# A change to a kernel

A Trainium2 kernel in Tile for eight cores. Each change is traced through the code before it is run; then its result is given, and at the end why.

## The reference

~~~python
import numpy as np
import jax
import jax.numpy as jnp
def _softmax(x, axis=-1):
    return jax.nn.softmax(x, axis=axis)
def _gelu(x):
    return jax.nn.gelu(x, approximate=True)
def _silu(x):
    return jax.nn.silu(x)
def _sigmoid(x):
    return jax.nn.sigmoid(x)
def _layernorm(x, axis=-1, eps=1e-05):
    m = jnp.mean(x, axis=axis, keepdims=True)
    v = jnp.var(x, axis=axis, keepdims=True)
    return (x - m) / jnp.sqrt(v + eps)
def _scatter_add(tgt, idx, src, axis=0):
    return tgt.at[idx].add(src)
def _segment_sum(src, seg, n):
    return jax.ops.segment_sum(src, seg, n)
kernel_name = 'mk_cond_resid_d2_seqx_r8_08b205'
def setup_float32(seed: int=0):
    np.random.seed(seed)
    _w = jnp.asarray
    def _rec_inputs():
        import jax
        import jax.numpy as jnp
        _rk = jax.random.key(0)
        x = -0.0003929 + 0.9999 * jax.random.normal(jax.random.fold_in(_rk, 1), (128, 32, 256), jnp.float32)
        _lenS = 32 - jax.random.randint(jax.random.fold_in(_rk, 7), (128,), 0, max(1, 32 // 4) + 1, jnp.int32)
        _lenS2 = 32 - jax.random.randint(jax.random.fold_in(_rk, 8), (128,), 0, max(1, 32 // 4) + 1, jnp.int32)
        cond_2048 = 0.00782532 + 1.00527 * jax.random.normal(jax.random.fold_in(_rk, 11), (128, 256), jnp.float32)
        return (x, cond_2048)
    x, cond_2048 = _rec_inputs()
    def _L0_cond_setup():
        import jax, jax.numpy as jnp
        import numpy as np
        HEADS = 16
        EPS = 1e-06
        def _rms_norm(x, g):
            xf = x.astype(jnp.float32)
            y = xf * jax.lax.rsqrt(jnp.mean(xf * xf, axis=-1, keepdims=True) + EPS)
            return y.astype(x.dtype) * g
        key = jax.random.key(0)
        ks = jax.random.split(key, 6)
        b, n, dim, emb_dim = (4, 256, 256, 256)
        d_head = dim // HEADS
        return {'x': jax.random.normal(ks[0], (b, n, dim), jnp.float32), 'emb': jax.random.normal(ks[1], (b, 1, emb_dim), jnp.float32), 'W_emb': jax.random.normal(ks[2], (emb_dim, 2 * dim), jnp.float32) * emb_dim ** (-0.5), 'b_emb': jnp.zeros((2 * dim,), jnp.float32), 'g_norm': jnp.ones((dim,), jnp.float32), 'W_qkv': jax.random.normal(ks[3], (dim, 3 * dim), jnp.float32) * dim ** (-0.5), 'g_q': jnp.ones((d_head,), jnp.float32), 'g_k': jnp.ones((d_head,), jnp.float32), 'W_out': jax.random.normal(ks[4], (dim, dim), jnp.float32) * dim ** (-0.5)}
    _L0_cond_all = _L0_cond_setup()
    _L0_cond_in = {k: v for k, v in _L0_cond_all.items() if k in ('W_emb', 'b_emb', 'g_norm', 'W_qkv', 'g_q', 'g_k', 'W_out')}
    del _L0_cond_all
    def _L1_cond_setup():
        import jax, jax.numpy as jnp
        import numpy as np
        B, T, D = (16, 128, 256)
        key = jax.random.key(0)
        k0, k1, k2, k3 = jax.random.split(key, 4)
        scale = 1.0 / np.sqrt(D)
        return {'initial_state': jax.random.normal(k0, (B, D), jnp.float32), 'inputs': jax.random.normal(k1, (B, T, D), jnp.float32), 'W_ih': jax.random.normal(k2, (D, 3 * D), jnp.float32) * scale, 'W_hh': jax.random.normal(k3, (D, 3 * D), jnp.float32) * scale, 'b_ih': jnp.zeros((3 * D,), jnp.float32), 'b_hh': jnp.zeros((3 * D,), jnp.float32)}
    _L1_cond_all = _L1_cond_setup()
    _L1_cond_in = {k: v for k, v in _L1_cond_all.items() if k in ('W_ih', 'W_hh', 'b_ih', 'b_hh')}
    del _L1_cond_all
    return {'x': x, 'cond_2048': cond_2048, 'L0_cond_W_emb': _L0_cond_in['W_emb'], 'L0_cond_b_emb': _L0_cond_in['b_emb'], 'L0_cond_g_norm': _L0_cond_in['g_norm'], 'L0_cond_W_qkv': _L0_cond_in['W_qkv'], 'L0_cond_g_q': _L0_cond_in['g_q'], 'L0_cond_g_k': _L0_cond_in['g_k'], 'L0_cond_W_out': _L0_cond_in['W_out'], 'L1_cond_W_ih': _L1_cond_in['W_ih'], 'L1_cond_W_hh': _L1_cond_in['W_hh'], 'L1_cond_b_ih': _L1_cond_in['b_ih'], 'L1_cond_b_hh': _L1_cond_in['b_hh']}
def reference_float32(x, cond_2048, L0_cond_W_emb, L0_cond_b_emb, L0_cond_g_norm, L0_cond_W_qkv, L0_cond_g_q, L0_cond_g_k, L0_cond_W_out, L1_cond_W_ih, L1_cond_W_hh, L1_cond_b_ih, L1_cond_b_hh):
    import jax
    import jax.numpy as jnp
    def _L0_cond_ref(x, emb, W_emb, b_emb, g_norm, W_qkv, g_q, g_k, W_out):
        import jax, jax.numpy as jnp
        import numpy as np
        HEADS = 16
        EPS = 1e-06
        def _rms_norm(x, g):
            xf = x.astype(jnp.float32)
            y = xf * jax.lax.rsqrt(jnp.mean(xf * xf, axis=-1, keepdims=True) + EPS)
            return y.astype(x.dtype) * g
        b, n, dim = x.shape
        h = HEADS
        d = dim // h
        scale_shift = emb @ W_emb + b_emb
        scale, shift = jnp.split(scale_shift, 2, axis=-1)
        xn = _rms_norm(x, g_norm) * (1.0 + scale) + shift
        qkv = xn @ W_qkv
        qkv = qkv.reshape(b, n, 3, h, d)
        q, k, v = jnp.moveaxis(qkv, 2, 0)
        q = jnp.swapaxes(q, 1, 2)
        k = jnp.swapaxes(k, 1, 2)
        v = jnp.swapaxes(v, 1, 2)
        q = _rms_norm(q, g_q)
        k = _rms_norm(k, g_k)
        logits = jnp.einsum('bhqd,bhkd->bhqk', q, k) * d ** (-0.5)
        attn = jax.nn.softmax(logits, axis=-1)
        o = jnp.einsum('bhqk,bhkd->bhqd', attn, v)
        o = jnp.swapaxes(o, 1, 2).reshape(b, n, dim)
        return o + o @ W_out
    def _L1_cond_ref(initial_state, inputs, W_ih, W_hh, b_ih, b_hh):
        import jax, jax.numpy as jnp
        import numpy as np
        B, T, D = (16, 128, 256)
        def cell(h, x):
            gi = x @ W_ih + b_ih
            gh = h @ W_hh + b_hh
            i_r, i_z, i_n = jnp.split(gi, 3, axis=-1)
            h_r, h_z, h_n = jnp.split(gh, 3, axis=-1)
            r = jax.nn.sigmoid(i_r + h_r)
            z = jax.nn.sigmoid(i_z + h_z)
            n = jnp.tanh(i_n + r * h_n)
            h_new = (1.0 - z) * n + z * h
            return (h_new, h_new)
        xs = jnp.swapaxes(inputs, 0, 1)
        _, hs = jax.lax.scan(cell, initial_state, xs)
        return jnp.swapaxes(hs, 0, 1)
    x = x + _L0_cond_ref(x, cond_2048[:, None, :], L0_cond_W_emb, L0_cond_b_emb, L0_cond_g_norm, L0_cond_W_qkv, L0_cond_g_q, L0_cond_g_k, L0_cond_W_out)
    x = x + _L1_cond_ref(cond_2048, x, L1_cond_W_ih, L1_cond_W_hh, L1_cond_b_ih, L1_cond_b_hh)
    return x
_drawn_inputs = setup_float32
def setup_float32(seed=0):
    import zlib
    import numpy as np
    out = dict(_drawn_inputs(seed))
    spreads = {'L0_cond_b_emb': (0.0, 0.1),
     'L0_cond_g_norm': (1.0, 0.2),
     'L0_cond_g_q': (1.0, 0.2),
     'L0_cond_g_k': (1.0, 0.2),
     'L1_cond_b_ih': (0.0, 0.318),
     'L1_cond_b_hh': (0.0, 0.46)}
    factors = {}
    for name, (base, spread) in spreads.items():
        noise = np.random.default_rng([zlib.crc32(name.encode()), seed]).standard_normal(out[name].shape)
        drawn = base * np.exp(spread * noise) if base else spread * noise
        out[name] = jnp.asarray(drawn.astype(out[name].dtype))
    for name, factor in factors.items():
        out[name] = (out[name] * factor).astype(out[name].dtype)
    return out
def setup_inputs():
    return {k: jnp.asarray(v).astype(jnp.bfloat16) for k, v in setup_float32(0).items()}
def reference(**inputs):
    out = reference_float32(**{k: v.astype(jnp.float32) for k, v in inputs.items()})
    return jax.tree.map(lambda v: v.astype(jnp.bfloat16), out)
~~~

## The kernel

This version passes the check below.

~~~python
import concourse.bass as bass
import concourse.tile as tile
from concourse import mybir
from concourse.masks import make_identity
BF = mybir.dt.bfloat16
F32 = mybir.dt.float32
AF = mybir.ActivationFunctionType
OP = mybir.AluOpType
ET = mybir.EngineType
AX = mybir.AxisListType
def input_shard_spec():
    sh = ("core_a", "core_b", "hbm")
    return {"x": (sh, None, None), "cond_2048": (sh, None)}
class Plan:
    HOP = {"P": 0.25, "A": 0.17, "D": 0.15, "L": 0.15, "X": 0.0}
    def __init__(self):
        self.ops, self.lastw, self.readers, self.pebank, self.bankrd, self.bonus = [], {}, {}, {}, {}, 0.0
    def at(self, name, t):
        self.op("X", 0.0, None, w=[name], start=t)
    def op(self, eng, dur, fn, r=(), w=(), b=(), start=0.0):
        i = len(self.ops)
        deps = set()
        for x in r:
            deps.add(self.lastw[x])
            self.readers.setdefault(x, set()).add(i)
        for x in w:
            deps |= self.readers.pop(x, set())
            if x in self.lastw:
                deps.add(self.lastw[x])
            self.lastw[x] = i
        for x in b:
            if x in self.pebank:
                deps.add(self.pebank[x])
            if eng == "P":
                deps |= self.bankrd.pop(x, set())
                self.pebank[x] = i
            else:
                self.bankrd.setdefault(x, set()).add(i)
        deps.discard(i)
        self.ops.append((eng, dur, fn, deps, tuple(b), start, self.bonus))
    def run(self, warm):
        n = len(self.ops)
        succ = [[] for _ in range(n)]
        for i, o in enumerate(self.ops):
            for d in o[3]:
                succ[d].append(i)
        tail = [0.0] * n
        for i in reversed(range(n)):
            o = self.ops[i]
            tail[i] = o[1] + max([tail[k] + (0.12 if self.ops[k][0] == o[0] and o[0] != "P" else 0.0 if self.ops[k][0] == o[0] else self.HOP[o[0]]) for k in succ[i]], default=0.0)
        tail = [tail[i] + self.ops[i][6] for i in range(n)]
        free, end = {}, [None] * n
        pe_end, rd_end = {}, {}
        left = [len(o[3]) for o in self.ops]
        ready = [i for i in range(n) if not left[i]]
        order = []
        while ready:
            best = None
            for i in ready:
                eng, dur, fn, deps, b, start, _ = self.ops[i]
                t = start
                for d in deps:
                    e2 = self.ops[d][0]
                    t = max(t, end[d] + (self.HOP[e2] if e2 != eng else 0.0 if eng == "P" else 0.12))
                for x in b:
                    t = max(t, (rd_end if eng == "P" else pe_end).get(x, 0.0) + 0.1)
                f = free.get(eng, 0.0) if eng != "X" else 0.0
                t0 = max(t, f)
                key = (t0, -tail[i])
                if best is None or t0 < best[0] - 1e-9 or (t0 <= best[0] + 1e-9 and -tail[i] < best[1]):
                    best = (t0, -tail[i], i)
            t0, _, i = best
            eng = self.ops[i][0]
            cand = i
            for k in ready:
                if self.ops[k][0] != eng or k == i:
                    continue
                o = self.ops[k]
                t = max(o[5], free.get(eng, 0.0))
                for d in o[3]:
                    e2 = self.ops[d][0]
                    t = max(t, end[d] + (self.HOP[e2] if e2 != eng else 0.0 if eng == "P" else 0.12))
                for x in o[4]:
                    t = max(t, (rd_end if eng == "P" else pe_end).get(x, 0.0) + 0.1)
                if t < t0 + 0.5 * self.ops[i][1] and tail[k] > tail[cand] and tail[k] - tail[i] > t - t0:
                    cand, tc_ = k, t
            if cand != i:
                i, t0 = cand, tc_
            eng, dur, fn, deps, b, start, _ = self.ops[i]
            if eng == "P" and t0 - free.get("P", t0) > 0.2:
                warm(free["P"], t0 - free["P"])
            end[i] = t0 + dur
            if eng != "X":
                free[eng] = end[i]
            for x in b:
                m = pe_end if eng == "P" else rd_end
                m[x] = max(m.get(x, 0.0), end[i] + (0.15 if eng == "P" else 0.0))
            if fn:
                fn()
            ready.remove(i)
            for k in succ[i]:
                left[k] -= 1
                if not left[k]:
                    ready.append(k)
def kernel(tc, ins, outs):
    nc = tc.nc
    out = outs[0]
    V_, A_, P_, T_ = nc.vector, nc.scalar, nc.gpsimd, nc.tensor
    def row(ap, n):
        return ap.rearrange("(o n) -> o n", o=1)
    def mm(o, l, r, start, stop=True):
        return T_.matmul(o, lhsT=l, rhs=r, start=start, stop=stop, skip_group_check=True)
    with tc.sbuf_pool(name="sb", bufs=1) as sb, tc.psum_pool(name="ps", bufs=1) as psp, \
            tc.manual_schedule(engines={ET.PE, ET.Activation, ET.DVE, ET.Pool}):
        PS = psp.tile([128, 8, 512], F32, name="PS")
        x_sb = sb.tile([128, 4, 256], BF, name="x_sb")
        cond = sb.tile([16, 256], BF, name="cond")
        wemb = sb.tile([128, 2, 512], BF, name="wemb")
        wqkv = sb.tile([128, 2, 768], BF, name="wqkv")
        wout = sb.tile([128, 2, 256], BF, name="wout")
        wih = sb.tile([128, 2, 768], BF, name="wih")
        whh = sb.tile([128, 2, 768], BF, name="whh")
        bemb = sb.tile([1, 512], BF, name="bemb")
        gn = sb.tile([1, 256], BF, name="gn")
        gqk = sb.tile([1, 2, 16], BF, name="gqk")
        bias2 = sb.tile([128, 768], BF, name="bias2")
        V_.memset(bias2[:], 0.0)
        xin = ins["x"][:, :, :].rearrange("(j g) t c -> (g t) j c", j=4)
        kp = lambda n: ins[n][:, :].rearrange("(k p) n -> p k n", p=128)
        nc.sync.dma_start(out=x_sb[:, 0:2], in_=xin[:, 0:2])
        nc.scalar.dma_start(out=x_sb[:, 2:4], in_=xin[:, 2:4])
        A_.preload_act_table_set("natural_log_exp_and_others")
        nc.sync.dma_start(out=cond[:], in_=ins["cond_2048"][:, :])
        nc.sync.dma_start(out=wemb[:], in_=kp("L0_cond_W_emb"))
        nc.sync.dma_start(out=wqkv[:], in_=kp("L0_cond_W_qkv"))
        ident = sb.tile([128, 128], BF, name="ident")
        make_identity(nc, ident[:])
        P_.dma_start(out=bemb[:], in_=row(ins["L0_cond_b_emb"][:], 512))
        P_.dma_start(out=gn[:], in_=row(ins["L0_cond_g_norm"][:], 256))
        mask8 = sb.tile([128, 8], BF, name="mask8")
        P_.memset(mask8[:], 1.0)
        P_.affine_select(out=mask8[:], in_=mask8[:], pattern=[[-16, 8]], compare_op=OP.is_ge, fill=0.0, base=0, channel_multiplier=1)
        P_.affine_select(out=mask8[:], in_=mask8[:], pattern=[[16, 8]], compare_op=OP.is_ge, fill=0.0, base=15, channel_multiplier=-1)
        P_.dma_start(out=gqk[:, 0], in_=row(ins["L0_cond_g_q"][:], 16))
        P_.dma_start(out=gqk[:, 1], in_=row(ins["L0_cond_g_k"][:], 16))
        P_.dma_start(out=bias2[0:1, :], in_=row(ins["L1_cond_b_ih"][:], 768))
        P_.dma_start(out=bias2[1:2, :], in_=row(ins["L1_cond_b_hh"][:], 768))
        wo = ins["L0_cond_W_out"][:, :].rearrange("(a k s d) n -> k s a d n", a=4, k=2, s=2)
        for k in range(2):
            for s in range(2):
                nc.sync.dma_start(out=wout[64 * s:64 * s + 64, k], in_=wo[k, s])
        nc.sync.dma_start(out=wih[:], in_=kp("L1_cond_W_ih"))
        nc.sync.dma_start(out=whh[:], in_=kp("L1_cond_W_hh"))
        ones = sb.tile([128, 512], BF, name="ones")
        V_.memset(ones[:], 1.0)
        eps = sb.tile([128, 1], F32, name="eps")
        V_.memset(eps[:], 1e-6)
        selc = sb.tile([2, 3], BF, name="selc")
        V_.memset(selc[:], 0.5)
        V_.memset(selc[:, 0:1], 1.0)
        V_.memset(selc[0:1, 1:2], 1.0)
        V_.memset(selc[0:1, 2:3], 0.0)
        seln = sb.tile([128, 128], BF, name="seln")
        V_.memset(seln[:], 0.0)
        V_.memset(seln[0:2], 0.5)
        V_.memset(seln[0:1], 1.0)
        bl = sb.tile([128, 2, 4, 32], BF, name="bl")
        V_.memset(bl[:], 0.0)
        trz = sb.tile([128, 32, 2], F32, name="trz")
        P_.memset(trz[:], 0.0)
        def warm(n, cols=128):
            for _ in range(n):
                mm(PS[:, 7, 512 - cols:512], ones[:, 0:128], ones[:, 0:cols], False)
        mm(PS[:, 7, :], ones[:, 0:128], ones[:], True)
        warm(7, 512)
        identh = sb.tile([128, 128], BF, name="identh")
        ident2 = sb.tile([128, 128], BF, name="ident2")
        ident4 = sb.tile([128, 128], BF, name="ident4")
        E32 = sb.tile([128, 2, 128], BF, name="E32")
        mc = sb.tile([128, 4], F32, name="mc")
        osum = sb.tile([128, 4, 16], BF, name="osum")
        perm = sb.tile([128, 2, 256], BF, name="perm")
        wa = sb.tile([128, 2, 768], BF, name="wa")
        G = sb.tile([128, 2, 16], BF, name="G")
        SH = sb.tile([128, 2, 128], BF, name="SH")
        condT = sb.tile([128, 2, 16], BF, name="condT")
        kcol = sb.tile([128, 1], F32, name="kcol")
        cols = sb.tile([128, 4], F32, name="cols")
        gqx = sb.tile([1, 2, 8, 16], BF, name="gqx")
        S = sb.tile([128, 2, 33, 16], BF, name="S")
        Bm = [sb.tile([128, 2, 16], BF, name=f"Bm{i}") for i in range(2)]
        Am = [sb.tile([128, 2, 16], BF, name=f"Am{i}") for i in range(2)]
        tz = [sb.tile([128, 32], F32, name=f"tz{i}") for i in range(2)]
        xr = sb.tile([128, 2, 2, 256], BF, name="xr")
        lns = sb.tile([128, 256], F32, name="lns")
        rsb = sb.tile([128, 256], F32, name="rsb")
        mask64 = sb.tile([128, 8, 8], BF, name="mask64")
        xf = sb.tile([128, 2, 2, 256], BF, name="xf")
        oneh = sb.tile([128, 16, 32], BF, name="oneh")
        SHW = sb.tile([128, 512], BF, name="SHW")
        vc = sb.tile([128, 16, 64], BF, name="vc")
        vbd = sb.tile([128, 64, 4, 16], BF, name="vbd")
        qbd = [sb.tile([128, 2, 16, 8, 8], BF, name=f"qbd{i}") for i in range(4)]
        kqs = [sb.tile([128, 2, 256], BF, name=f"kqs{i}") for i in range(4)]
        qn = [sb.tile([128, 2, 256], BF, name=f"qn{i}") for i in range(2)]
        sq = [sb.tile([128, 2, 256], BF, name=f"sq{i}") for i in range(4)]
        kh = [sb.tile([128, 512], BF, name=f"kh{i}") for i in range(2)]
        lnr = [sb.tile([128, 256], F32, name=f"lnr{i}") for i in range(4)]
        rT = [sb.tile([128, 256], BF, name=f"rT{i}") for i in range(4)]
        ssq = sb.tile([128, 4], F32, name="ssq")
        rr = sb.tile([128, 4], F32, name="rr")
        junk = [sb.tile([128, 256], BF, name=f"junk{i}") for i in range(4)]
        dg = [sb.tile([128, 128], BF, name=f"dg{i}") for i in range(4)]
        pes = [sb.tile([128, 16, 32], BF, name=f"pe{i}") for i in range(4)]
        pts = [sb.tile([128, 16, 32], BF, name=f"pt{i}") for i in range(4)]
        oTs = [sb.tile([128, 256], BF, name=f"oT{i}") for i in range(4)]
        sms = [sb.tile([128, 16], F32, name=f"sm{i}") for i in range(4)]
        nms = [sb.tile([128, 16], BF, name=f"nm{i}") for i in range(4)]
        x2T = sb.tile([128, 2, 32, 16], BF, name="x2T")
        bcol = sb.tile([128, 6, 3], F32, name="bcol")
        gir = [sb.tile([128, 8, 2, 16], BF, name=f"gir{i}") for i in range(2)]
        giz = [sb.tile([128, 8, 2, 16], BF, name=f"giz{i}") for i in range(2)]
        gin = [sb.tile([128, 8, 2, 16, 2], BF, name=f"gin{i}") for i in range(2)]
        every = sb.tile([128, 6, 8, 256], BF, name="every")
        stage = sb.tile([128, 6, 256], BF, name="stage")
        V_.memset(SH[:], 0.0)
        pl = Plan()
        phase = [0, 0]
        op = pl.op
        for name, t in (("x", 11.7), ("cond", 12.0), ("wemb", 13.6), ("wqkv", 14.8), ("wout", 15.6), ("wih", 17.0), ("gqk", 15.0), ("bias2", 15.3), ("whh", 18.2)):
            pl.at(name, t)
        pm = PS[:, 3]
        def consts():
            V_.tensor_scalar_mul(identh[:], ident[:], -0.5)
            V_.tensor_scalar_mul(ident2[:], ident[:], 2.0)
            V_.tensor_scalar_mul(ident4[:], ident[:], 4.0)
        def masks():
            V_.tensor_reduce(mc[:], mask8[:].rearrange("p (a s) -> p a s", s=2), op=OP.add, axis=AX.X)
            V_.tensor_copy(osum[:], mc[:].unsqueeze(2).to_broadcast([128, 4, 16]))
            V_.tensor_copy(mask64[:], mask8[:].unsqueeze(2).to_broadcast([128, 8, 8]))
        def bl_of():
            for i in range(2):
                V_.tensor_copy(bl[:, i, :, 8 * i:8 * i + 8], mask8[:].unsqueeze(1).to_broadcast([128, 4, 8]))
        pl.at("mask8", 11.0)
        pl.at("start", 10.4)
        pl.bonus = 3.0
        op("D", 0.16, bl_of, ["mask8"], ["bl"])
        op("D", 0.335, lambda: V_.tensor_copy(oneh[:], ident[:, 0:16].unsqueeze(2).to_broadcast([128, 16, 32])), ["mask8"], ["oneh"])
        op("D", 0.17, lambda: V_.tensor_copy(E32[:].rearrange("p i (h d) -> p (i h) d", d=16), ident[:, 0:16].unsqueeze(2).to_broadcast([128, 16, 16])), ["mask8"], ["E32"])
        op("D", 0.45, masks, ["mask8"], ["masks"])
        pl.bonus = 0.0
        for i in range(4):
            op("D", 0.55, lambda i=i: V_.memset(vbd[:, 16 * i:16 * i + 16].rearrange("p n a d -> p (n a d)"), 0.0), ["start"], [f"vz{i}"])
        op("D", 0.3, lambda: V_.memset(perm[:], 0.0), ["start"], ["permz"])
        op("D", 0.4, consts, ["mask8"], ["consts"])
        for j in range(4):
            if j % 2 == 0:
                op("A", 0.4, lambda j=j: A_.activation(junk[j][:], x_sb[:, j], AF.Square, accum_out=ssq[:, j:j + 1]), ["x"], [f"ssq{j}"])
            else:
                op("D", 0.335, lambda j=j: V_.scalar_tensor_tensor(junk[j][:], x_sb[:, j], 1.0, x_sb[:, j], OP.mult, OP.mult, accum_out=ssq[:, j:j + 1]), ["x"], [f"ssq{j}"])
        op("A", 0.19, lambda: A_.activation(rr[:], ssq[:], AF.Ln, scale=1.0 / 256, bias=eps[:]), [f"ssq{j}" for j in range(4)], ["rr0"])
        op("A", 0.1, lambda: A_.activation(rr[:], rr[:], AF.Exp, scale=-0.5), ["rr0"], ["rr"])
        def cond_t():
            for k in range(2):
                mm(pm[:, k * 16:k * 16 + 16], cond[:, k * 128:k * 128 + 128], ident[0:16, 0:16], k == 0)
        op("P", 0.06, cond_t, ["cond"], ["pmc"], [3])
        op("D", 0.1, lambda: V_.tensor_copy(condT[:], pm[:, 0:32].rearrange("p (k b) -> p k b", k=2)), ["pmc"], ["condT"], [3])
        def emb():
            for m in range(2):
                mm(pm[:, 128 + m:129 + m], gn[:, m * 128:m * 128 + 128], ones[0:1, 0:1], False)
            for m in range(4):
                mm(pm[:, 64 + m * 16:80 + m * 16], bemb[:, m * 128:m * 128 + 128], ones[0:1, 0:16], False)
            for m in (2, 3, 0, 1):
                for k in range(2):
                    mm(pm[:, 64 + m * 16:80 + m * 16], wemb[:, k, m * 128:m * 128 + 128], condT[:, k], False)
        op("P", 0.4, emb, ["condT", "wemb"], ["pme"], [3])
        for j in range(4):
            pl.bonus = 36.0 - j
            op("D", 0.163, lambda j=j: V_.tensor_scalar_mul(dg[j][:], ident[:], rr[:, j:j + 1]), ["rr"], [f"dg{j}"])
            def xt(j=j):
                h, j2 = j // 2, j % 2
                for k in range(2):
                    mm(PS[:, 4 * h, k * 256 + j2 * 128:k * 256 + j2 * 128 + 128], x_sb[:, j, k * 128:k * 128 + 128], dg[j][:], j2 == 0 and k == 0)
            op("P", 0.12, xt, [f"dg{j}"], [f"xt{j}"], [4 * (j // 2)])
        pl.bonus = 30.0
        op("D", 0.1, lambda: V_.tensor_copy(SH[:, :, 0:16], pm[:, 96:128].rearrange("p (m b) -> p m b", m=2)), ["pme"], ["SH"], [3])
        op("D", 0.067, lambda: V_.tensor_copy(cols[:, 0:2], pm[:, 128:130]), ["pme"], ["cols0"], [3])
        op("D", 0.1, lambda: V_.scalar_tensor_tensor(G[:], pm[:, 64:96].rearrange("p (m b) -> p m b", m=2), 1.0, cols[:, 0:2].unsqueeze(2).to_broadcast([128, 2, 16]), OP.add, OP.mult), ["cols0"], ["G"], [3])
        def bc(a, h):
            return a[:, 8 * h:8 * h + 8].unsqueeze(2).to_broadcast([128, 8, 32])
        tok = lambda a: a.rearrange("p (b t) -> p b t", t=32)
        for c, bank in ((256, 6), (0, 5)):
            def shw(c=c, bank=bank):
                for k in range(2):
                    mm(PS[:, bank, 0:256], SH[:, k], wqkv[:, k, c:c + 256], k == 0)
            op("P", 0.25, shw, ["SH", "wqkv"], [f"pshw{c}"], [bank])
            op("A", 0.27, lambda c=c, bank=bank: A_.copy(SHW[:, c:c + 256], PS[:, bank, 0:256]), [f"pshw{c}"], [f"shw{c}"], [bank])
        for h in range(2):
            pl.bonus = 35.0 - h
            for k in range(2):
                dst = xr[:, k, h]
                op("D", 0.335, lambda h=h, k=k, dst=dst: V_.tensor_tensor(tok(dst), tok(PS[:, 4 * h, k * 256:k * 256 + 256]), bc(G[:, k], h), OP.mult),
                   [f"xt{2 * h}", f"xt{2 * h + 1}", "G"], [f"xm{h}{k}"], [4 * h])
        for h in (1, 0):
            for k in range(2):
                src = xr[:, k, h]
                op("L", 0.567, lambda h=h, k=k, src=src: P_.tensor_tensor(tok(xf[:, k, h]), tok(src), bc(SH[:, k, 0:16], h), OP.add), ["SH", f"xm{h}{k}"], [f"xf{h}{k}"])
        pl.bonus = 30.0
        def gcols():
            V_.tensor_copy(gqx[:], gqk[:].unsqueeze(2).to_broadcast([1, 2, 8, 16]))
        op("D", 0.135, gcols, ["gqk"], ["gqx"])
        def pcols():
            for s in range(2):
                mm(PS[:, 7, 256 + s:257 + s], gqx[:, s].rearrange("o h d -> o (h d)"), ones[0:1, 0:1], s == 0)
        op("P", 0.06, pcols, ["gqx"], ["pcols"], [7])
        def kc():
            V_.tensor_copy(cols[:, 2:4], PS[:, 7, 256:258])
            V_.scalar_tensor_tensor(kcol[:], cols[:, 2:3], 0.25, cols[:, 3:4], OP.mult, OP.mult)
        op("D", 0.26, kc, ["pcols"], ["kcol"], [7])
        GB = (1, 5, 2, 0)
        tile_of = lambda n, f: PS[:, GB[n], f * 256:f * 256 + 256]
        ssb = (PS[:, 3, 0:256], PS[:, 7, 0:256], PS[:, 3, 256:512], PS[:, 1, 0:256])
        flat = lambda a: a.rearrange("p a n -> p (a n)")
        def proj(n):
            for f in range(2):
                c0 = (256 if n < 2 else 0) + f * 128
                m = slice(c0, c0 + 128)
                for k in range(2):
                    st = f == 0 and k == 0
                    if n < 2:
                        mm(tile_of(n, f), wqkv[:, k, m], xr[:, k, n], st)
                    else:
                        mm(tile_of(n, f).rearrange("p (b t) -> p b t", t=16), wqkv[:, k, m], tok(flat((xr if n == 2 else xf)[:, k]))[:, :, 16 * (n - 2):16 * (n - 2) + 16], st)
        def proj_shift(n):
            for f in range(2):
                c0 = (256 if n < 2 else 0) + f * 128
                if n < 2:
                    mm(tile_of(n, f), SHW[:, c0:c0 + 128], flat(oneh[:, 8 * n:8 * n + 8]), False)
                else:
                    mm(tile_of(2, f).rearrange("p (b t) -> p b t", t=16), SHW[:, c0:c0 + 128], oneh[:, :, 0:16], False)
        def p_ss(n):
            for f in range(2):
                mm(ssb[n], flat(bl[:, f]), sq[n][:, f], f == 0)
        def p_rb(n):
            for f in range(2):
                mm(tile_of(n, f), E32[:, f], rT[n][:], f == 0)
        def p_mul(n):
            if n < 2:
                V_.scalar_tensor_tensor(kh[n][:], flat(kqs[n][:]), kcol[:], PS[:, GB[n]], OP.mult, OP.mult)
            else:
                V_.tensor_tensor(flat(qn[n - 2][:]), flat(kqs[n][:]), PS[:, GB[n]], OP.mult)
        def group(n):
            bk, sk = [GB[n]], [(3, 7, 3, 1)[n]]
            srcs = [["xm00", "xm01"], ["xm10", "xm11"], ["xm00", "xm01", "xm10", "xm11"], ["xf00", "xf01", "xf10", "xf11"]][n]
            op("P", 0.55, lambda: proj(n), srcs + ["wqkv"], [f"p{n}"], bk)
            if n < 3:
                op("P", 0.27, lambda: proj_shift(n), [f"p{n}", "oneh", "shw256" if n < 2 else "shw0"], [f"p{n}"], bk)
            op("A", 0.478, lambda: A_.copy(flat(kqs[n][:]), PS[:, GB[n]]), [f"p{n}"], [f"s{n}"], bk)
            if n < 3:
                op("D", 0.335, lambda: V_.tensor_tensor(sq[n][:], kqs[n][:], kqs[n][:], OP.mult), [f"s{n}"], [f"sq{n}"])
            else:
                op("A", 0.478, lambda: A_.activation(flat(sq[n][:]), PS[:, GB[n]], AF.Square), [f"p{n}"], [f"sq{n}"], bk)
            op("P", 0.25, lambda: p_ss(n), [f"sq{n}", "bl"], [f"ss{n}"], sk)
            op("A", 0.358, lambda: A_.activation(lnr[n][:], ssb[n], AF.Ln, scale=1.0 / 16, bias=eps[:]), [f"ss{n}"], [f"ln{n}"], sk)
            op("A", 0.307, lambda: A_.activation(rT[n][:], lnr[n][:], AF.Exp, scale=-0.5), [f"ln{n}"], [f"rT{n}"])
            op("P", 0.25, lambda: p_rb(n), [f"rT{n}", "E32"], [f"rb{n}"], bk)
            if n == 3:
                pl.bonus = 4.0
            op("D", 0.663, lambda: p_mul(n), [f"rb{n}", f"s{n}"] + (["kcol"] if n < 2 else []), [f"n{n}"], bk)
        def v_mm(h):
            for b in range(8):
                for a in range(4):
                    for k in range(2):
                        mm(PS[32 * a:32 * a + 32, 4 * h, b * 64:b * 64 + 64], xf[:, k, h, b * 32:b * 32 + 32], wqkv[:, k, 512 + 64 * a:576 + 64 * a], b == 0 and k == 0)
        def v_ev(h):
            A_.copy(vc[:, 8 * h:8 * h + 8].rearrange("p b n -> p (b n)"), PS[:, 4 * h])
        def v_x(h, a):
            rows = slice(32 * a, 32 * a + 32)
            (P_ if a < 2 else V_).tensor_copy(vbd[rows, 32 * h:32 * h + 32, a], vc[rows, 8 * h:8 * h + 8].rearrange("p b (i d) -> p (b i) d", d=16))
        def values(h):
            op("P", 1.2, lambda: v_mm(h), [f"xf{h}0", f"xf{h}1", "wqkv"], [f"pv{h}"], [4 * h])
            op("A", 0.478, lambda: v_ev(h), [f"pv{h}"], [f"vc{h}"], [4 * h])
            for a in range(4):
                op("L" if a < 2 else "D", 0.55 if a < 2 else 0.25, lambda a=a: v_x(h, a), [f"vc{h}", f"vz{2 * h}", f"vz{2 * h + 1}"], [f"vbd{h}{a}"])
        def qbd_of(eng, c, f, u):
            src = qn[c // 2][:, f].rearrange("p (b t) -> p b t", t=16)[:, :, 8 * (c % 2):8 * (c % 2) + 8]
            eng.tensor_tensor(qbd[c][:, f, 8 * u:8 * u + 8], src[:, 8 * u:8 * u + 8].unsqueeze(2).to_broadcast([128, 8, 8, 8]),
                              mask64[:].unsqueeze(1).to_broadcast([128, 8, 8, 8]), OP.mult)
        def qbd_l(c, f, u):
            qbd_of(P_, c, f, u)
        Lb = lambda u: PS[:, 3 + u, 0:256]
        bs = lambda u: slice(8 * u, 8 * u + 8)
        bk_ = lambda a: a.rearrange("p (b k) -> p b k", k=32)
        def att_l(c, u, f):
            for b in range(8):
                mm(PS[64 * f:64 * f + 64, 3 + u, b * 32:b * 32 + 32], qbd[c][:, f, 8 * u + b].rearrange("p h t -> p (h t)"), kh[u][:, f * 256 + b * 32:f * 256 + b * 32 + 32], b == 0)
        def att_m(c, u):
            V_.tensor_reduce(nms[c][:, bs(u)], bk_(Lb(u)), op=OP.max, axis=AX.X, negate=True)
        def att_sub(c, u):
            mm(bk_(Lb(u)), ident[:], nms[c][:, bs(u)].unsqueeze(2).to_broadcast([128, 8, 32]), False)
        def att_exp(c, u):
            A_.activation(pes[c][:, bs(u)], bk_(Lb(u)), AF.Exp)
        def att_tr(c, u):
            V_.transpose(pts[c][:, bs(u)].rearrange("p b k -> p (b k)"), pes[c][:, bs(u)].rearrange("p b k -> p (b k)"))
        def att_av(c, d, n=4):
            for b in range(d, d + n):
                for k in range(2):
                    mm(PS[:, 5, k * 256 + b * 16:k * 256 + b * 16 + 16], vbd[:, 4 * b + 2 * k:4 * b + 2 * k + 2].rearrange("p i a d -> p (i a d)"),
                       pts[c][:, b, 16 * k:16 * k + 16], b == 0 and k == 0)
        def av_of(s):
            return PS[64 * s:64 * s + 64, 5].rearrange("p (n s t) -> p n s t", s=2, t=8)[:, :, s]
        def att_s(c):
            for i in range(4):
                s = i % 2
                mm(PS[64 * s:64 * s + 64, 4, 256 + (i // 2) * 128:384 + (i // 2) * 128].rearrange("p (b t) -> p b t", t=8), osum[:].rearrange("p a d -> p (a d)"),
                   pts[c][:, :, 8 * i:8 * i + 8], i < 2)
        def att_sev(c):
            A_.activation(lns[:], PS[:, 4, 256:512], AF.Ln)
            A_.activation(rsb[:], lns[:], AF.Exp, scale=-1.0)
        def att_div(c, s):
            rows = slice(64 * s, 64 * s + 64)
            V_.tensor_tensor(oTs[c][rows].rearrange("p (n t) -> p n t", t=8), av_of(s), rsb[rows].rearrange("p (n t) -> p n t", t=8), OP.mult)
        def att_sum(c, u):
            V_.tensor_reduce(sms[c][:, bs(u)], pes[c][:, bs(u)], op=OP.add, axis=AX.X)
            V_.reciprocal(sms[c][:, bs(u)], sms[c][:, bs(u)])
        def att_nrm(c, u):
            P_.tensor_tensor(pes[c][:, bs(u)], pes[c][:, bs(u)], sms[c][:, bs(u)].unsqueeze(2).to_broadcast([128, 8, 32]), OP.mult)
        def att_ev(c, s):
            (A_.copy if s == 0 else V_.tensor_copy)(oTs[c][64 * s:64 * s + 64].rearrange("p (n t) -> p n t", t=8), av_of(s))
        X = PS[:, 6, 0:256].rearrange("p (m n) -> p m n", m=2)
        def pro_x(c):
            for m in range(2):
                for j in range(4):
                    mm(X[:, m, j * 32:j * 32 + 32].rearrange("p (g t) -> p g t", g=4), x_sb[:, j, m * 128:m * 128 + 128], ident[:].rearrange("p (g t) -> p g t", g=4)[:, :, 8 * c:8 * c + 8], m == 0 and j == 0)
        def pro_o(c):
            for m in range(2):
                for k in range(2):
                    for w in (perm, wout):
                        mm(X[:, m], w[:, k, m * 128:m * 128 + 128], oTs[c][:, k * 128:k * 128 + 128], False)
        def x2_ev(c):
            A_.copy(x2T[:, :, 8 * c:8 * c + 8].rearrange("p m t b -> p m b t"), X.rearrange("p m (b t) -> p m b t", t=8))
        def logits(c, engs):
            for u in range(2):
                for f in range(2):
                    e = engs[2 * u + f]
                    op(e, 1.1 if e == "L" else 0.36, lambda e=e, f=f, u=u: qbd_of(P_ if e == "L" else V_, c, f, u), ["masks", f"n{2 + c // 2}"], [f"qbd{c}{f}{u}"])
            for u in range(2):
                for f in range(2):
                    op("P", 0.28, lambda f=f, u=u: att_l(c, u, f), [f"qbd{c}{f}{u}", f"n{u}"], [f"L{c}{u}{f}"], [3 + u])
        def scores(c):
            for u in range(2):
                op("D", 0.331, lambda u=u: att_m(c, u), [f"L{c}{u}0", f"L{c}{u}1"], [f"nm{c}{u}"], [3 + u])
            for u in range(2):
                op("P", 0.13, lambda u=u: att_sub(c, u), [f"nm{c}{u}"], [f"sb{c}{u}"], [3 + u])
                op("A", 0.264, lambda u=u: att_exp(c, u), [f"sb{c}{u}"], [f"e{c}{u}"], [3 + u])
        pl.bonus = 34.0
        group(0)
        group(2)
        pl.bonus = 32.0
        group(1)
        pl.bonus = 24.0
        for h in range(2):
            values(h)
        pl.bonus = 32.0
        logits(0, "DDDL")
        scores(0)
        pl.bonus = 29.0
        group(3)
        pl.bonus = 0.0
        def perms():
            for s in range(2):
                rows = slice(64 * s, 64 * s + 64)
                for k in range(2):
                    P_.tensor_copy(perm[rows, k].rearrange("p (a k s d) -> p k s a d", a=4, k=2, s=2)[:, k, s], ident[rows, 64 * s:64 * s + 64].rearrange("p (a d) -> p a d", d=16))
        op("L", 0.75, perms, ["n2", "permz"], ["perm"])
        def pbias():
            for m in range(6):
                mm(PS[:, 7, 264 + 3 * m:267 + 3 * m], bias2[0:2, m * 128:m * 128 + 128], selc[:], m == 0)
        op("P", 0.18, pbias, ["bias2"], ["pbias"], [7])
        op("D", 0.083, lambda: V_.tensor_copy(bcol[:], PS[:, 7, 264:282].rearrange("p (m s) -> p m s", s=3)), ["pbias"], ["bcol"], [7])
        for i in range(2):
            for c in range(2):
                op("L", 0.24, lambda i=i, c=c: P_.tensor_copy(gin[i][:, :, c, :, 0], bcol[:, 4 + c, 2:3].unsqueeze(2).to_broadcast([128, 8, 16])), ["bcol"], [f"ginc{i}{c}"])
        pl.bonus = 30.0
        for u in range(2):
            op("D", 0.335, lambda u=u: att_tr(0, u), [f"e0{u}"], [f"pt0{u}"])
        op("P", 0.25, lambda: att_s(0), ["pt00", "pt01", "masks"], ["psm0"], [4])
        op("A", 0.68, lambda: att_sev(0), ["psm0"], ["sm0"], [4])
        op("A", 1.283, lambda: A_.preload_act_table_set("exp_and_others"), ["ln3", "rT3", "rT0", "rT1", "rT2", "sm0"], ["table"])
        for u in range(2):
            for d in (2 * u, 2 * u + 1):
                op("P", 0.23, lambda d=d: att_av(0, 4 * d), [f"pt0{u}"] + [f"vbd{u}{a}" for a in range(4)], [f"av0{d}"], [5])
        for s in range(2):
            op("D", 0.335, lambda s=s: att_div(0, s), ["sm0"] + [f"av0{d}" for d in range(4)], [f"oT0{s}"], [5])
        op("P", 0.25, lambda: pro_x(0), ["x"], ["X0"], [6])
        op("P", 0.4, lambda: pro_o(0), ["oT00", "oT01", "wout", "X0", "perm"], ["X0"], [6])
        op("A", 0.264, lambda: x2_ev(0), ["X0"], ["x20"], [6])
        pl.bonus = 20.0
        logits(1, "DDDL")
        scores(1)
        pl.bonus = 0.0
        for u in range(2):
            for f in range(2):
                op("L", 1.1, lambda f=f, u=u: qbd_l(2, f, u), ["n3", "masks"], [f"qbd2{f}{u}"])
        pl.bonus = 1.0
        op("D", 0.469, lambda: V_.tensor_scalar_mul(wa[:], whh[:], 0.5), ["whh"], ["wa"])
        op("D", 0.077, lambda: V_.tensor_scalar_mul(S[:, :, 0], condT[:], -2.0), ["condT"], ["S0"])
        op("D", 0.077, lambda: V_.tensor_scalar_mul(Bm[0][:], condT[:], 2.0), ["condT"], ["B0"])
        R = PS[:, 0, 0:32]
        Z = PS[:, 1, 0:32]
        N = PS[:, 2, 0:64]
        so = PS[:, 2, 64:128]
        nn = PS[:, 2, 128:160]
        gsl = lambda gate: PS[:, (7, 7, 6)[gate], (0, 256, 256)[gate]:(256, 512, 512)[gate]].rearrange("p (c t b) -> p c t b", c=2, t=8)
        def gi_mm(g, gate):
            for c in range(2):
                m = slice(gate * 256 + c * 128, gate * 256 + c * 128 + 128)
                for k in range(2):
                    mm(gsl(gate)[:, c], wih[:, k, m], x2T[:, k, g * 8:(g + 1) * 8], c == 0 and k == 0)
                if gate == 2:
                    mm(gsl(gate)[:, c], bias2[:, m], seln[:].rearrange("o (t b) -> o t b", t=8), False)
        def gi_ev(g, gate):
            o = (gir, giz, gin)[gate][g % 2]
            o = (o[:, :, :, :, 1] if gate == 2 else o[:]).rearrange("p t c b -> p c t b")
            s = 1 if gate == 2 else 0
            if gate == 2:
                A_.copy(o, gsl(gate))
            else:
                V_.tensor_tensor(o, gsl(gate), bcol[:, gate * 2:gate * 2 + 2, s:s + 1].unsqueeze(3).to_broadcast([128, 2, 8, 16]), OP.add)
        def inject(t, gate):
            p, tl = (t // 8) % 2, t % 8
            mm((R, Z, N)[gate], (ident2, ident2, ident4)[gate][:], (gir, giz, gin)[gate][p][:, tl], True)
        def hmm(t, gate, W, v):
            for c in range(2):
                m = slice(gate * 256 + c * 128, gate * 256 + c * 128 + 128)
                for k in range(2):
                    if gate < 2:
                        mm((R, Z)[gate][:, c * 16:c * 16 + 16], W[:, k, m], v[:, k, :], False)
                    else:
                        mm(N[:, c * 32:c * 32 + 32].rearrange("p (b s) -> p b s", s=2), W[:, k, m],
                           v[:, k, :].unsqueeze(2).to_broadcast([128, 16, 2]), False)
        CH = [(0, 8), (8, 8), (16, 8), (24, 4), (28, 2), (30, 2)]
        v3 = lambda a: a.rearrange("p (c b) -> p c b", c=2)
        with tc.collective(replica_groups=[list(range(8))], shared_outs=[every[:]], sems=6) as cc:
            def out_x(c):
                t0, n = CH[c]
                for m in range(2):
                    mm(PS[0:16 * n, 5, m * 128:m * 128 + 128], x2T[:, m, t0:t0 + n].rearrange("p t b -> p (t b)"), ident[:], m == 0)
            def out_pe(c):
                t0, n = CH[c]
                for m in range(2):
                    mm(PS[0:16 * n, 5, m * 128:m * 128 + 128], S[:, m, t0 + 1:t0 + n + 1, :].rearrange("p t b -> p (t b)"), identh[:], False)
            def out_ev(c):
                n = CH[c][1]
                A_.copy(stage[0:16 * n, c], PS[0:16 * n, 5, 0:256])
            def out_bc(c):
                n = CH[c][1]
                cc.remote_dma_broadcast_einops(every[0:16 * n, c], stage[0:16 * n, c], remote_sem=cc.sems[c], repeat="R p f -> S p R f")
                cc.wait_inc(cc.sems[c], 16, acquire=[every[0:16 * n, c]])
            def out_dma(c, qs):
                t0, n = CH[c]
                for t in range(n):
                    qs[t % len(qs)].dma_start(out=out[:, t0 + t, :].rearrange("(r b) e -> b r e", r=8), in_=every[t * 16:t * 16 + 16, c])
            pl.bonus = 40.0
            gate_in = ["bcol", "ginc00", "ginc01", "ginc10", "ginc11"]
            for gate in (0, 1, 2):
                def first(gate=gate):
                    phase[0] = 1
                    gi_mm(0, gate)
                op("P", 0.25, first, ["x20", "wih", "bias2"], [f"pgi{gate}"], [(7, 7, 6)[gate]])
            for gate in (0, 1, 2):
                op("A" if gate == 2 else "D", 0.264 if gate == 2 else 0.335, lambda gate=gate: gi_ev(0, gate), [f"pgi{gate}"] + gate_in, [f"gi{gate}"], [(7, 7, 6)[gate]])
            def warm_plan(t, gap):
                if 16.2 < t < 20.0:
                    return
                b = 7 if phase[0] == 0 else 3
                for _ in range(int((gap - 0.1) / 0.08 if t > 20.0 else (gap - 0.3) / (0.15 if t < 13.0 else 0.09))):
                    mm(PS[:, b, 384:512], ones[:, 0:128], ones[:, 0:128], False)
            pl.run(warm_plan)
            for _ in range(5):
                mm(PS[:, 3, 384:512], ones[:, 0:128], ones[:, 0:128], False)
            fill, real = {}, {}
            def put(t, n, *fs):
                fill.setdefault(t, []).extend(fs)
                real[t] = real.get(t, 0) + n
            for c in (2, 3):
                for u in range(2):
                    put(8 * c - 15 + u, 256, lambda c=c, u=u: att_l(c, u, 0), lambda c=c, u=u: att_l(c, u, 1))
            for f in range(2):
                for u in range(2):
                    put(2 + u, 0, lambda f=f, u=u: qbd_l(3, f, u))
            for c in (3, 2, 1):
                e = 8 * c
                if c > 1:
                    put(e - 12, 0, lambda c=c: att_m(c, 0))
                    put(e - 11, 256, lambda c=c: att_sub(c, 0), lambda c=c: att_m(c, 1), lambda c=c: att_exp(c, 0))
                    put(e - 10, 256, lambda c=c: att_sub(c, 1), lambda c=c: att_exp(c, 1))
                put(e - 8, 256, lambda c=c: pro_x(c), lambda c=c: att_sum(c, 0), lambda c=c: att_nrm(c, 0))
                put(e - 7, 0, lambda c=c: att_sum(c, 1), lambda c=c: att_nrm(c, 1))
                put(e - 6, 0, lambda c=c: att_tr(c, 0))
                put(e - 5, 256, lambda c=c: att_av(c, 0, 8), lambda c=c: att_tr(c, 1))
                put(e - 4, 256, lambda c=c: att_av(c, 8, 8), lambda c=c: att_ev(c, 0), lambda c=c: att_ev(c, 1))
                put(e - 3, 1024, lambda c=c: pro_o(c), lambda c=c: x2_ev(c))
                put(e - 2, 1024, lambda c=c: gi_mm(c, 0), lambda c=c: gi_mm(c, 1), lambda c=c: gi_ev(c, 0))
                put(e - 1, 512, lambda c=c: gi_mm(c, 2), lambda c=c: gi_ev(c, 2))
            for c, b in enumerate((8, 16, 25)):
                put(b, 512, lambda c=c: out_x(c), lambda c=c: out_pe(c), lambda c=c: out_ev(c))
                put(b + 1, 0, lambda c=c: out_bc(c), lambda c=c: out_dma(c, [nc.sync]))
            put(28, 256, lambda: out_x(3), lambda: out_pe(3), lambda: out_ev(3))
            put(29, 0, lambda: out_bc(3), lambda: out_dma(3, [nc.sync]))
            put(30, 256, lambda: out_x(4), lambda: out_pe(4), lambda: out_ev(4))
            put(31, 256, lambda: out_bc(4), lambda: out_dma(4, [nc.sync]), lambda: out_x(5))
            for t in range(32):
                n = (768 - real.get(t, 0) + 128) // 256
                bank = 7 if t % 8 in (0, 1, 2, 3, 4) and t < 24 else 3 if t > 23 or t % 8 == 7 else 5
                for _ in range(max(n, 0)):
                    put(t, 0, lambda bank=bank: mm(PS[:, bank, 256:512], ones[:, 0:128], ones[:, 0:256], False))
            for t in range(32):
                q = t % 2
                inject(t, 0)
                if t > 0:
                    hmm(t, 0, wa, Am[q])
                inject(t, 1)
                if t > 0:
                    hmm(t, 1, wa, Am[q])
                hmm(t, 0, whh, Bm[q])
                inject(t, 2)
                if t > 0:
                    hmm(t, 2, wa, Am[q])
                hmm(t, 2, whh, Bm[q])
                hmm(t, 1, whh, Bm[q])
                A_.activation(trz[:, :, 1], R, AF.Tanh, scale=0.25)
                A_.activation(tz[q][:], Z, AF.Tanh, scale=-0.25)
                V_.tensor_tensor_scan(so, trz[:].rearrange("p a s -> p (a s)"), N, 0.0, OP.mult, OP.add)
                An = Am[1 - q][:]
                Bn = Bm[1 - q][:]
                V_.scalar_tensor_tensor(An, v3(tz[q][:]), 1.0, S[:, :, t], OP.subtract, OP.mult)
                A_.activation(nn, so.rearrange("p (a s) -> p a s", s=2)[:, :, 1], AF.Tanh, scale=0.25)
                V_.scalar_tensor_tensor(Bn, v3(tz[q][:]), 1.0, v3(nn), OP.add, OP.mult)
                for f in fill.get(t, []):
                    f()
                V_.scalar_tensor_tensor(S[:, :, t + 1], An, -0.5, Bn, OP.mult, OP.subtract)
                if t in (6, 14, 22):
                    gi_ev(t // 8 + 1, 1)
            out_pe(5)
            out_ev(5)
            out_bc(5)
            out_dma(5, [nc.sync])
~~~

## The check

Each version is built for the chip and then run in the instruction-level simulator with its race detector on. The run must end, and the outputs must be finite and agree with the reference within bounds. A version can fail by a data race, a semaphore race, a deadlock, NaN or inf, wrong values, a read of memory that it has not written, or a refusal by the build. The simulator fills memory that was never written with NaN and refuses most reads of bytes that still belong to an earlier tile. Tile gives a tile its slot at its first write; tiles of one tag take their slots in the order in which the code first writes them, while other ready work may be reordered; a deadlock over slots is found when the kernel is built. The race detector takes semaphore waits and drains, with what follows from them, as order. Queue order serves between TensorE's matmuls and transposes, except in the row-tile case below; on another engine it does not order a compute instruction's write after an earlier compute instruction's read, whatever the distance. It also counts as data races, when nothing orders them, two engines on one PSUM bank and 32-partition quadrant, reads included; two matmuls from different row tiles of one tiling mode into one bank and quadrant; and two Pool instructions in which different Q7 cores both read or both write the same 16 partitions, the cores being counted from each operand's start partition. A wait on an engine's compute instruction covers its earlier compute instructions. Most reads of SBUF or PSUM bytes last written under another tensor's name are refused, padding included.

## Change 1, to the kernel above

~~~diff
--- before.py
+++ after.py
@@ -124,7 +124,6 @@
         gn = sb.tile([1, 256], BF, name="gn")
         gqk = sb.tile([1, 2, 16], BF, name="gqk")
         bias2 = sb.tile([128, 768], BF, name="bias2")
-        V_.memset(bias2[:], 0.0)
         xin = ins["x"][:, :, :].rearrange("(j g) t c -> (g t) j c", j=4)
         kp = lambda n: ins[n][:, :].rearrange("(k p) n -> p k n", p=128)
         nc.sync.dma_start(out=x_sb[:, 0:2], in_=xin[:, 0:2])
@@ -160,6 +159,7 @@
         V_.memset(selc[:, 0:1], 1.0)
         V_.memset(selc[0:1, 1:2], 1.0)
         V_.memset(selc[0:1, 2:3], 0.0)
+        V_.memset(bias2[:], 0.0)
         seln = sb.tile([128, 128], BF, name="seln")
         V_.memset(seln[:], 0.0)
         V_.memset(seln[0:2], 0.5)
@@ -172,7 +172,7 @@
             for _ in range(n):
                 mm(PS[:, 7, 512 - cols:512], ones[:, 0:128], ones[:, 0:cols], False)
         mm(PS[:, 7, :], ones[:, 0:128], ones[:], True)
-        warm(7, 512)
+        warm(3, 512)
         identh = sb.tile([128, 128], BF, name="identh")
         ident2 = sb.tile([128, 128], BF, name="ident2")
         ident4 = sb.tile([128, 128], BF, name="ident4")
@@ -227,7 +227,7 @@
         pl = Plan()
         phase = [0, 0]
         op = pl.op
-        for name, t in (("x", 11.7), ("cond", 12.0), ("wemb", 13.6), ("wqkv", 14.8), ("wout", 15.6), ("wih", 17.0), ("gqk", 15.0), ("bias2", 15.3), ("whh", 18.2)):
+        for name, t in (("x", 11.2), ("cond", 11.7), ("wemb", 12.7), ("wqkv", 13.9), ("wout", 14.6), ("wih", 16.1), ("gqk", 14.1), ("bias2", 14.9), ("whh", 17.3)):
             pl.at(name, t)
         pm = PS[:, 3]
         def consts():
@@ -241,8 +241,8 @@
         def bl_of():
             for i in range(2):
                 V_.tensor_copy(bl[:, i, :, 8 * i:8 * i + 8], mask8[:].unsqueeze(1).to_broadcast([128, 4, 8]))
-        pl.at("mask8", 11.0)
-        pl.at("start", 10.4)
+        pl.at("mask8", 11.2)
+        pl.at("start", 11.0)
         pl.bonus = 3.0
         op("D", 0.16, bl_of, ["mask8"], ["bl"])
         op("D", 0.335, lambda: V_.tensor_copy(oneh[:], ident[:, 0:16].unsqueeze(2).to_broadcast([128, 16, 32])), ["mask8"], ["oneh"])
@@ -571,10 +571,10 @@
             for gate in (0, 1, 2):
                 op("A" if gate == 2 else "D", 0.264 if gate == 2 else 0.335, lambda gate=gate: gi_ev(0, gate), [f"pgi{gate}"] + gate_in, [f"gi{gate}"], [(7, 7, 6)[gate]])
             def warm_plan(t, gap):
-                if 16.2 < t < 20.0:
+                if 15.0 < t < 18.8 or t < 11.7:
                     return
                 b = 7 if phase[0] == 0 else 3
-                for _ in range(int((gap - 0.1) / 0.08 if t > 20.0 else (gap - 0.3) / (0.15 if t < 13.0 else 0.09))):
+                for _ in range(int((gap - 0.1) / 0.08 if t > 18.8 else (gap - 0.3) / (0.15 if t < 12.6 else 0.09))):
                     mm(PS[:, b, 384:512], ones[:, 0:128], ones[:, 0:128], False)
             pl.run(warm_plan)
             for _ in range(5):
~~~

### Trace

1. Hunks in order.
 - The early `V_.memset(bias2[:], 0.0)` goes; it covered 128 x 768 bf16.
 - The same memset returns after the `selc` memsets, ahead of `seln`.
 - `warm(7, 512)` becomes `warm(3, 512)`: PSUM bank 7, all 512 columns.
 - The `pl.at` times of the loads change, then those of `mask8` and `start`; these are planner numbers only.
 - `warm_plan` gets new thresholds: it emits matmuls into bank 7 or 3, columns 384:512.

2. Warm-up count. `mm(PS[:, 7, :], ones[:, 0:128], ones[:], True)` still stands before `warm(3, 512)`, so all of bank 7 is written with `start=True` before the accumulating warm matmuls. Three instead of seven add fewer multiples of 128. Does a later group read this sum? `pcols` opens with `s == 0`, `p_ss(1)` with `f == 0`, `pbias` with `m == 0`, and `gi_mm` with `c == 0 and k == 0`. Each opens its own group, and columns it has not yet written find their bit cleared and overwrite. The count does not reach a result.

3. Planner times. `pl.at` creates an "X" operation with no function; `start` shifts only the simulated ready time. Could a new order break a dependence? `run` takes an operation only when `left[k]` reaches 0, and `op` derives edges from names and from the `b` banks. For bank 3, `cond_t`, `emb`, `p_ss(0)`, `p_ss(2)` and `att_l` keep their recorded order, since each P op on a bank depends on `pebank[x]` and on the readers in `bankrd`. So another emission order still respects every edge, and the data waits themselves come from the tile accesses.

4. Warm matmuls of the planner. In phase 0 they go to `PS[:, 7, 384:512]`, in phase 1 to bank 3. Do they land inside an open group with live columns? In bank 7 before phase 1 the live columns are 0:256 (`ssb[1]`), 256:258 and 264:282; none meets 384:512. `first` sets `phase[0] = 1` before `gi_mm(0, gate)`, so no bank-7 warm follows the first gate matmul. In bank 3 the live columns at that point are `Lb(0)`, 0:256; the `ssb[2]` columns 256:512 were consumed for `rb2`, ahead of `x20`. All of these use `start=False`, which clears no bit. On the skill's PSUM page a plain matmul (not a transpose) clears bits only with `first_mm`, so other groups keep theirs. With `t < 11.7` returning early there are simply fewer of them.

5. The moved memset. Who writes `bias2`, and in which code order? After the change:
 - `P_.dma_start(out=bias2[0:1, :], in_=row(ins["L1_cond_b_ih"][:], 768))`
 - `P_.dma_start(out=bias2[1:2, :], in_=row(ins["L1_cond_b_hh"][:], 768))`
 - then the `wo` loads, `wih`, `whh`, `ones`, `eps`, `selc`
 - then `V_.memset(bias2[:], 0.0)`, over all 128 partitions, rows 0 and 1 included.
 Before the change the memset came first and the loads then filled rows 0 and 1. Now the memset is the later writer of the same bytes, so it is made to wait for both loads and then erases them.

6. Is there a later write that restores the biases? `bias2` appears afterwards only as an operand: in `pbias`, `bias2[0:2, m * 128:m * 128 + 128]`, and in `gi_mm`, `bias2[:, m]`. `pl.at("bias2", 14.9)` writes nothing. Rows 0 and 1 therefore read as zero for every reader.

7. Consequences. `pbias` gives 0 for all 18 columns, so `bcol` is 0: m = 0 and m = 5 alike. `gi_ev` for gates 0 and 1 adds 0 instead of the r and z biases, at t-group 0, 1 and 3 alike. `gin[..., 0]` is filled from `bcol[:, 4 + c, 2:3]`, thus 0, and the `seln` matmul for gate 2 adds 0. The GRU runs without `b_ih` and `b_hh`.

8. Are the true biases zero? The base setup uses `jnp.zeros`, but the second `setup_float32` replaces them: `'L1_cond_b_ih': (0.0, 0.318)` and `'L1_cond_b_hh': (0.0, 0.46)`. Gate r and z preactivations lose a term of about 0.56 spread, the candidate about 0.32 plus r times 0.46. With tanh and sigmoid that moves h by tenths, in all 32 steps, far above bf16 rounding. All values stay finite.

9. Could it be a race rather than wrong values? The accesses are to one tile and Tile tracks write after write between the DMA and the memset, so an order exists; it is just the wrong one. No unwritten memory is read either, as every byte of `bias2` is zeroed.

10. Weighing. The warm and planner changes close. The memset after the two bias loads is certain on every schedule and drops the biases. The forecast is finite output that misses the reference.

Verdict before the run: it gives wrong values (chance of passing: 3 in 100).

### Result

The version gave wrong values.

~~~text
AssertionError: relative error 1.139168e-01 > 2e-2
assert 0.11391682556862189 < 0.02
~~~

## Trying a fix

Steps 5 to 7 already found this fault: the relocated `V_.memset(bias2[:], 0.0)` erases rows 0 and 1 after both bias loads, so `b_ih` and `b_hh` vanish. The message's relative error 1.139168e-01 against 2e-2 fits that loss. The memset must precede both loads in the code.

~~~diff
--- before.py
+++ after.py
@@ -125,4 +125,5 @@
         gqk = sb.tile([1, 2, 16], BF, name="gqk")
         bias2 = sb.tile([128, 768], BF, name="bias2")
+        V_.memset(bias2[:], 0.0)
         xin = ins["x"][:, :, :].rearrange("(j g) t c -> (g t) j c", j=4)
         kp = lambda n: ins[n][:, :].rearrange("(k p) n -> p k n", p=128)
@@ -160,5 +161,4 @@
         V_.memset(selc[0:1, 1:2], 1.0)
         V_.memset(selc[0:1, 2:3], 0.0)
-        V_.memset(bias2[:], 0.0)
         seln = sb.tile([128, 128], BF, name="seln")
         V_.memset(seln[:], 0.0)
~~~

The zero fill again comes before `bias2[0:1, :]` and `bias2[1:2, :]` are loaded, so the loads wait for it and rows 0 and 1 keep the biases, while rows 2 to 127 stay zero for the `seln` matmul. No tile is added. The shorter `warm(3, 512)` and the new planner times remain; a reordered emission could hide a second fault, but its dependences and banks were traced as kept, so that risk weighs little. Chance of passing: 93 in 100.

The patched version passed the check.

The run confirms that the restored order cures the fault; it was not run on a chip. The patch takes back the memset's later place and keeps the warm-up and planner edits, which were run only together, not one by one. "The memset must precede both loads" holds for a memset of the whole tile; `bias2[0:2, m]` with `seln[0:2]` in `gi_mm`, as `pbias` reads it, would need no zero rows.

## Why change 1 failed

The rule comes from the code and from Tile's tracking of accesses to one tile: where two writes cover the same bytes, the later one in program order leaves its data. In the passing kernel `V_.memset(bias2[:], 0.0)` stood ahead of the two `P_.dma_start` loads, so the loads wrote last. A chip would be harmed too, since the program itself orders the erasing write last.

The trace in hindsight. Step 5 decided it, with step 6 showing that no later write restores the rows and step 8 that the biases are not zero. The sum in step 8 recounts: the root of 0.318 squared plus 0.46 squared is 0.56.

Step 4 has no support for "there are simply fewer of them": the skipped window moved from 16.2 to 20.0 down to 15.0 to 18.8, so a long enough planned gap starting between 18.8 and 20.0 now emits warm matmuls that the old condition skipped, and the net count is not shown. Its column check does not depend on the count.

The result bears out step 9: a value error was reported, not a race or an unwritten read. The patched version keeps the warm-up and planner edits, so those hunks together do no harm to the check in the simulator.

To carry over. When a memset is moved down in program order, look for loads or other writes into the bytes it covers which it now follows, and check whether anything writes those bytes again before they are read.
